# A change to a kernel

A Trainium2 kernel in raw Bass. Each change is traced through the code before it is run; then its result is given, and at the end why.

## The inputs

The reference program's inputs, by name, type and shape:

~~~text
L0_attn_hidden_states: float32 [8, 256, 128]
L0_attn_Wq: float32 [128, 128]
L0_attn_Wk: float32 [128, 128]
L0_attn_Wv: float32 [128, 128]
L0_attn_Wb: float32 [4, 128]
L0_attn_qconv_w: float32 [128, 4]
L0_attn_kconv_w: float32 [128, 4]
L0_attn_vconv_w: float32 [128, 4]
L0_attn_fir_short_w: float32 [4, 32, 3]
L0_attn_fir_long_w: float32 [4, 32, 63]
L0_attn_gate_w1: float32 [256, 160]
L0_attn_gate_b1: float32 [256]
L0_attn_gate_w2: float32 [16, 256]
L0_attn_log_temp: float32 [4]
L0_attn_base_bias: float32 [4, 4]
L0_attn_floor_raw: float32 [4, 4]
L0_attn_onorm_w: float32 [32]
L0_attn_Wo: float32 [128, 128]
L0_ffn_Wg: float32 [128, 8]
L0_ffn_W11: float32 [8, 128, 256]
L0_ffn_W12: float32 [8, 128, 256]
L0_ffn_W2: float32 [8, 256, 128]
~~~

## The kernel

This version passes the check below. Parts that the changes do not touch are left out, as marked.

~~~python
from contextlib import ExitStack
import concourse.bass as bass
from concourse import mybir
F32 = mybir.dt.float32
F32R = mybir.dt.float32r
ALU = mybir.AluOpType
ACT = mybir.ActivationFunctionType
AX = mybir.AxisListType
P = 128
B, L, D = 8, 256, 128
H, DH = 4, 32
C = 32
NPAIR = B // 2
TOK = 2 * L
NT = TOK // P
M = TOK // C
NC = L // C
HB = C // 2
KS, KL = 3, 63
LAGS = 3
NP = 4
HID = 256
E, FF = 8, 256
FC = FF // P
A1_VEC, A2_VEC, MIX_VEC, A1_POOL, B_VEC = 6, 22, 5, 28, 16
PADS_READY, ALL_CONSTS = 7, 33
def gv(*halves):
# ... lines 28 to 41 stand in the diff
        [("gate", 1), ("sig", 1), ("value", 1), ("fuse", 1), ("norm", 0), ("gate", 2)],
        [("sig", 2), ("value", 2), ("gate", 3), ("fuse", 2)], [("g", 0), ("weigh", 0)], [("g", 1), ("mask", 0)],
# ... lines 44 to 55 stand in the diff
    START[at:at] = rest[:count]
    del rest[:count]
for items in SCAN[:-1]:
    if rest and not any(what == "g" for what, _ in items):
        items.append(rest.pop(0))
assert not rest
# ... lines 62 to 70 stand in the diff
for expert in range(E):
    ALONE += [*y(expert), *gv(*(i for i in (2 * expert + 4, 2 * expert + 5) if i < E * FC))]
PATHS = (0, 3, 1, 2)
def build(nc, x, early, taps_row, late, flr, w11, w12, w2, out):
    ctx = ExitStack()
    with ctx:
        def sb(name, *shape):
            return ctx.enter_context(nc.sbuf_tensor(name, [P, *shape], F32))
        def sem(name):
            return ctx.enter_context(nc.semaphore(name))
        def parts(room, *widths):
            at = 0
            for w in widths:
                yield room[:, at:at + w]
                at += w
        x_sb = sb("x_sb", 2 * B, D)
        xnp = sb("xnp", B, KS + L)
        v_hc = sb("v_hc", B, 2 + NC, DH)
        short_hc = sb("short_hc", B * NC, DH)
        long_hc = sb("long_hc", B * NC, DH)
        toep_room = sb("toep_room", DH * LAGS * C)
        toep = toep_room[:, :].rearrange("p (c k) -> p c k", c=DH)
        early_sb = sb("early_sb", D + H + KS)
        wv_sb, wb_sb, fs_sb = parts(early_sb, D, H, KS)
        late_sb = sb("late_sb", 3 * D + 2 * HID + 2 + 2 * H * NP + E + 2 * NP + 2)
        (wq_sb, wk_sb, wo_sb, w1x, w1s, b1_sb, w2r, wg_sb, bias_hc, floor_hc, logt, on_sb) = parts(
            late_sb, D, D, D, HID, HID, 2, 2 * H * NP, E, NP, NP, 1, 1)
        taps_room = sb("taps_room", 3 * 4 * D)
        taps = taps_room[:, :].rearrange("p (k j d) -> p k j d", k=3, j=4)
        wqc, wkc, wvc = sb("wqc", 4, D), sb("wkc", 4, D), sb("wvc", 4, D)
        wbe = sb("wbe", H, C)
        w2e = sb("w2e", 2, H, C)
# ... lines 103 to 109 stand in the diff
        off_up = sb("off_up", DH)
        mh = sb("mh", 64)
        id16 = sb("id16", HB, HB)
        before, after = sb("before", E, E), sb("after", E, E)
        st = sb("st", 3, 2 * B)
        v_room = sb("v_room", 4 * TOK + 8)
        vf = [v_room[:, (TOK + 4) * k:(TOK + 4) * (k + 1)].rearrange("p (b l) -> p b l", b=2) for k in range(2)]
        sf = [v_room[:, TOK * k + 8:TOK * k + TOK + 8].rearrange("p (b l) -> p b l", b=2) for k in (2, 3)]
        qf, kf, tb = sb("qf", M, C), sb("kf", M, C), sb("tb", M, C)
        qk_hc, qk_sq = sb("qk_hc", 2, M, DH), sb("qk_sq", 2, M, DH)
        ss, rn = sb("ss", 2, M), sb("rn", 2, M)
        beta = sb("beta", M, C)
        kn_next = sb("kn_next", M, DH)
        kq_t = sb("kq_t", 2, M, C)
        kb = sb("kb", M, DH)
        nbm = sb("nbm", M, C)
        a_hc, a_t, a_off_t = sb("a_hc", M, C), sb("a_t", M, C), sb("a_off_t", M, C)
        attn_next = sb("attn_next", M, C)
        a_it, t_it, prod = sb("a_it", HB, HB), sb("t_it", HB, HB), sb("prod", HB * HB // 4)
        t16 = sb("t16", M, C)
        kn, q_t, attn_t = (taps_room[:, TOK * k:TOK * k + TOK].rearrange("p (m c) -> p m c", c=C) for k in range(3))
        vb = sb("vb", M, DH)
        t16_t, y_sb = sb("t16_t", M, C), sb("y_sb", M, C)
        t32_t, wneg_t = sb("t32_t", M, C), sb("wneg_t", M, C)
        u_sb, s_sb = sb("u_sb", 2, DH), sb("s_sb", 2, DH)
        delta_hc = sb("delta_hc", M, DH)
        psq = sb("psq", NP, M, DH)
        pcen = toep_room[:, 0:NP * TOK].rearrange("p (a m d) -> p a m d", a=NP, m=M)
        xn = psq[:, :, :, :].rearrange("p a m d -> p (a m d)").rearrange("p (j d) -> p j d", d=D)
        xsq = w2_sb
        pmean, pvar = sb("pmean", NP, M), sb("pvar", NP, M)
        stats, stats_t = sb("stats", M, C), sb("stats_t", M, C)
        hm = sb("hm", 2, TOK)
        lg = sb("lg", M, C)
        lb = sb("lb", M, NP)
        g0, gm, g1, pr = sb("g0", M), sb("gm", M), sb("g1", M), sb("pr", M, NP)
        oh = sb("oh", M, DH)
        o_t = sb("o_t", TOK)
        x1_two = [sb(f"x1_{k}", NT, D) for k in range(2)]
        cen2 = sb("cen2", NT, D)
        sq2 = psq[:, NP - 1, :, :].rearrange("p m d -> p (m d)").rearrange("p (j d) -> p j d", d=D)
        st2 = sb("st2", 4, NT)
        x2t, x2_hi, x2_lo = sb("x2t", TOK), sb("x2_hi", TOK), sb("x2_lo", TOK)
        rs, rt, ru = sb("rs", NT, E), sb("rt", NT, E), sb("ru", NT, E)
        cmp, cmq = (lg[:, M // 2 * k:M // 2 * k + M // 2, :].rearrange("p m t -> p (m t)").rearrange(
            "p (j e f) -> p j e f", e=E, f=E) for k in range(2))
        sg = toep_room[:, NP * TOK:(NP + 2) * TOK].rearrange("p (k n) -> p k n", k=2)
        raw = v_room[:, 0:E * FF].rearrange("p (e f) -> p e f", e=E)
        fu = v_room[:, 0:4 * TOK].rearrange("p (k f n) -> p k f n", k=2, f=FC)
        ps = [ctx.enter_context(nc.psum_tensor(f"ps{i}", [P, 512], F32)) for i in range(8)]
        GATE, VALUE, YB = (5, 0), (6, 1), 7
        FIR = (2, 3, 5, 6)
        shear_d = nc.dram_tensor("shear_d", [C, D, LAGS * C], F32).ap()
        a_d = nc.dram_tensor("a_d", [M, P, C], F32).ap()
        t_d = nc.dram_tensor("t_d", [M, P, C], F32).ap()
        names = """early_loaded late_loaded expert_loaded x_first_loaded x_rest_loaded zeros_ready consts_ready pool_consts shear_stored
        toep_loaded t_zeroed w_scaled
        xn_ready xt_done xt_copied v_proj v_silu v_ready short_first short_ready ln_cen ln_sq ln_ms ln_rs
        fir_done long_ready temp_act temp_vec stats_zero
        q_done k_done beta_done q_silu k_silu b_tanh bt_ready qk_ready qk_squared ms_ready rn_ready beta_ready kq_ready
        kb_ready nbm_ready g_done a_ready attn_ready at_ready aoff_ready a_stored a_items t_items t_stored t16_loaded
        moved vb_ready t16t_ready y_done y_ready t32_done t32_ready w_done w_ready u_done s_done o_done
        p_copied delta_ready cen_ready psq_ready stats_ready hmid_done hm_ready lg_done ex_in ex_out mix_ready
        osq_ready om_ready orn_ready mix_vec ot_ready wo_done x1_ready
        b_cen b_sq b_ms b_rs xn2_ready x2t_done x2t_ready x2_split w_split raw_loaded r_done r_in r_ex gate_done val_done sg_ready fu_ready
# ... lines 175 to 178 left out
        def freed(eng, name, value):
            if value > 0:
                eng.wait_ge(s[name], value)
# ... lines 182 to 191 left out
        def pipeline(body):
            for b in range(-1, NPAIR):
                of = [pair if 0 <= pair < NPAIR else None for pair in (b + 2, b + 1, b, b - 1)]
# ... lines 195 to 202 left out
        def _(sp):
# ... lines 204 to 214 left out
            sp.dma_start(t_d.rearrange("m p j -> p m j"), t16[:, :, :]).then_inc(s["t_zeroed"], 16)
# ... lines 216 to 221 left out
            def first(u):
# ... lines 223 to 237 left out
                sp.dma_start(t16[:, :, :], t_d.rearrange("m p j -> p m j")).then_inc(s["t16_loaded"], 16)
            first(0)
            sp.wait_ge(s["v_ready"], NPAIR)
            sp.wait_ge(s["short_ready"], NPAIR)
            sp.dma_start(raw, w11.rearrange("e d f -> d e f")).then_inc(s["raw_loaded"], 16)
            for u in range(1, NPAIR):
                first(u)
        @block.gpsimd
        def _(pool):
# ... lines 247 to 251 left out
            link(pool.memset(ones[:], 1.0))
# ... lines 253 to 256 left out
            link(pool.affine_select(out=ident[:], in_=ones[:], compare_op=ALU.is_equal, fill=0.0, base=0,
                                    pattern=[[-1, P]], channel_multiplier=1))
            pool.memset(t16[:], 0.0).then_inc(s["zeros_ready"], 1)
# ... lines 260 to 268 left out
                link(pool.affine_select(out=neg_low[q, :], in_=neg_low[q, :], compare_op=ALU.is_gt, fill=0.0,
                                        base=0, pattern=[[-1, C]], channel_multiplier=1))
                link(pool.affine_select(out=keep_up[q, :], in_=keep_up[q, :], compare_op=ALU.is_ge, fill=0.0,
                                        base=0, pattern=[[1, C]], channel_multiplier=-1))
                link(pool.affine_select(out=off_up[q, :], in_=off_up[q, :], compare_op=ALU.is_ge, fill=0.0,
                                        base=HB - 1, pattern=[[0, C]], channel_multiplier=-1))
                link(pool.affine_select(out=off_up[q, :], in_=off_up[q, :], compare_op=ALU.is_ge, fill=0.0,
                                        base=-HB, pattern=[[1, C]], channel_multiplier=0))
            link(pool.affine_select(out=before[:], in_=before[:], compare_op=ALU.is_gt, fill=0.0, base=0,
                                    pattern=[[1, E], [-1, E]], channel_multiplier=0))
            link(pool.affine_select(out=after[:], in_=after[:], compare_op=ALU.is_gt, fill=0.0, base=0,
                                    pattern=[[-1, E], [1, E]], channel_multiplier=0))
            link(pool.affine_select(out=id16[:], in_=id16[:], compare_op=ALU.is_equal, fill=0.0, base=0,
                                    pattern=[[1, HB], [-1, HB]], channel_multiplier=0))
            pool.memset(stats[:], 0.0).then_inc(s["consts_ready"], 1)
            def norms(u):
                pool.wait_ge(s["ms_ready"], u + 1)
                pool.tensor_tensor(rn[:, :, :], ss[:, :, :], mh[:, 0:2 * M].rearrange("p (a m) -> p a m", a=2),
                                   ALU.pow).then_inc(s["rn_ready"], 1)
            def first(u):
                chain = chained(pool, "a1_pool", u, A1_POOL)
                pool.wait_ge(s["beta_ready"], u + 1)
                pool.tensor_tensor(nbm[:, :, :], beta[:, :, :], neg_low[:, :].unsqueeze(1).to_broadcast([P, M, C]),
                                   ALU.mult).then_inc(s["nbm_ready"], 1)
                pool.wait_ge(s["at_ready"], u + 1)
                freed(pool, "y_done", u)
                pool.tensor_tensor(a_off_t[:, :, :], a_t[:, :, :], off_up[:, :].unsqueeze(1).to_broadcast([P, M, C]),
                                   ALU.mult).then_inc(s["aoff_ready"], 1)
                pool.wait_ge(s["a_items"], u * 32 + 32)
                freed(pool, "t_stored", u * 32)
                chain(pool.tensor_tensor(t_it[:, :, :], a_it[:, :, :], id16[:, :, :], ALU.add))
                for j in range(1, HB - 1):
                    n = HB - 1 - j
                    pj = prod[:, 0:n * j].rearrange("p (i k) -> p i k", k=j)
                    chain(pool.tensor_tensor(pj, a_it[:, j + 1:HB, j:j + 1].to_broadcast([P, n, j]),
                                             t_it[:, j:j + 1, 0:j].to_broadcast([P, n, j]), ALU.mult))
                    ins = pool.tensor_tensor(t_it[:, j + 1:HB, 0:j], t_it[:, j + 1:HB, 0:j], pj, ALU.add)
                    if j < HB - 2:
                        chain(ins)
                    else:
                        ins.then_inc(s["t_items"], 1)
                chain.end()
            def mix_norm(t):
                pool.wait_ge(s["om_ready"], t + 1)
                pool.tensor_tensor(g1[:, :], gm[:, :], mh[:, 0:M], ALU.pow).then_inc(s["orn_ready"], 1)
            def body(u, t, b, c):
                if b is not None and t is not None:
                    mix_norm(b)
                if b is not None:
                    pool.wait_ge(s["b_ms"], b + 1)
                    pool.tensor_tensor(st2[:, 2, :], st2[:, 1, :], mh[:, 0:NT], ALU.pow).then_inc(s["b_rs"], 1)
                if u is not None:
                    norms(u)
                    first(u)
                if u is None and t is not None:
                    mix_norm(t)
            norms(0)
# ... lines 326 to 332 stand in the diff
            same = [p * E * FC + i - j for j in range(1, p * E * FC + i + 1)]
            same = [g for g in same if bank_of(*divmod(g, E * FC)) == bank_of(p, i)]
            return same[0] + 1 if same else 0
        def out_bank(p, e):
            return (YB, 2)[e % 2] if p == NPAIR - 1 else YB
        OUT_AFTER, X2T_AFTER = 6, 7
        @block.tensor
        def _(pe):
            def heads(bank, col, n, lhs, rhs, **kw):
                for h in range(H):
                    q = slice(C * h, C * h + C)
                    ins = pe.matmul(bank[q, col:col + n], lhs(q), rhs(q), skip_group_check=True, **kw)
                return ins
            def chunks(ms, bank, n, lhs, rhs):
                for m in ms:
                    ins = heads(bank(m), n * m % 512, n, lambda q: lhs(q, m), lambda q: rhs(q, m),
                                start=True, stop=True)
                return ins
            def held():
                pe.wait_ge(s["pool_consts"], PADS_READY)
            pe.wait_ge(s["pool_consts"], PADS_READY)
            def turn(i):
                pe.wait_ge(s["xn_ready"], min(i, 1) + 1)
                for j in range(NT):
                    ins = pe.transpose(ps[i][:, P * j:P * j + P], xn[:, NT * i + j, :], ident[:, :])
                ins.then_inc(s["xt_done"], 1)
            def project_v(i):
                pe.wait_ge(s["w_scaled"], 13)
                pe.wait_ge(s["xt_copied"], i + 1)
                for k in range(4):
                    ins = pe.matmul(ps[4 + i][:, :], wvc[:, k, :], xnp[:, 2 * i:2 * i + 2, k:k + L],
                                    start=(k == 0), stop=(k == 3))
                ins.then_inc(s["v_proj"], 1)
            def conv(u, part):
                if part == 0:
                    pe.wait_ge(s["w_scaled"], 8)
                    freed(pe, "attn_ready", u)
                    if u == NPAIR - 1:
                        pe.wait_ge(s["fu_ready"], 12)
                bank, w, done = ((1, wkc, "k_done"), (0, wqc, "q_done"))[part // 2]
                for k in (part % 2 * 2, part % 2 * 2 + 1):
                    ins = pe.matmul(ps[bank][:, :], w[:, k, :], xnp[:, bass.ds(u * 2, 2), k:k + L],
                                    start=(k == 0), stop=(k == 3))
                if part % 2:
                    ins.then_inc(s[done], 1)
            def project(u):
                for part in range(4):
                    conv(u, part)
            def project_beta(u):
                pe.wait_ge(s["w_scaled"], 9)
                pe.wait_ge(s["k_silu"], u + 1)
                pe.matmul(ps[1][:, :], wbe[:, :, :], xnp[:, bass.ds(u * 2, 2), KS:KS + L],
                          start=True, stop=True).then_inc(s["beta_done"], 1)
            def scores(u1, half):
                if half == 0:
                    held()
                    pe.wait_ge(s["kq_ready"], u1)
                    pe.wait_ge(s["q_silu"], u1)
                    pe.wait_ge(s["b_tanh"], u1)
                ins = chunks(range(8 * half, 8 * half + 8), lambda m: ps[m // 8], 64, lambda q, m: kq_t[q, 0, m, :],
                             lambda q, m: kq_t[q, :, m, :])
                ins.then_inc(s["g_done"], 1)
            def long_filter(c):
                for lag in range(LAGS):
                    ins = heads(ps[FIR[c // 8]], c % 8 * B * NC, B * NC,
                                lambda q: toep[q, c, C * lag:C * lag + C],
                                lambda q: v_hc[q, :, 2 - lag:2 - lag + NC, c],
                                start=(lag == 0), stop=(lag == LAGS - 1))
                if c % 8 == 7:
                    ins.then_inc(s["fir_done"], 1)
            turn(0)
            pe.wait_ge(s["xt_copied"], 1)
            project(0)
            project_v(0)
            project_beta(0)
            pe.wait_ge(s["b_tanh"], 1)
            for i in range(1, NPAIR):
                turn(i)
            project_v(1)
            project_v(2)
            scores(1, 0)
            scores(1, 1)
            project_v(3)
            pe.wait_ge(s["v_ready"], NPAIR)
            pe.wait_ge(s["toep_loaded"], 64)
            for c in range(16):
                long_filter(c)
            project(1)
            pe.wait_ge(s["long_ready"], 2)
            def expert_product(bank, high, low, i):
                cols = (slice(None), i // FC, slice(P * (i % FC), P * (i % FC) + P))
                for k, (a, c) in enumerate(((high, x2_hi), (low, x2_hi), (high, x2_lo))):
                    ins = pe.matmul(bank[:, :], a[cols].bitcast(F32R), c[:, :].bitcast(F32R), start=(k == 0), stop=(k == 2))
                return ins
            def body(u, t, b, c):
                u1 = None if u is None else u + 1
                (t1, t_16) = (None, None) if t is None else (t + 1, t * 16 + 16)
                def gate(i, p=b):
# ... lines 431 to 439 left out
                def value(i, p=b):
                    if p is None:
                        return
                    freed(pe, "fu_ready", units_before(p, i))
                    expert_product(ps[VALUE[bank_of(p, i)]], w12_sb, w12_lo, i).then_inc(s["val_done"], 1)
                def down(e, p=b):
                    if p is None:
                        return
                    pe.wait_ge(s["fu_ready"], p * E * FC + FC * e + FC)
# ... lines 449 to 451 left out
                    if e == OUT_AFTER and p < NPAIR - 1:
                        pe.wait_ge(s["x1_ready"], p + 2)
                    if e == X2T_AFTER and p < NPAIR - 1:
                        pe.wait_ge(s["x2t_ready"], p + 2)
                    freed(pe, "acc_done", p * E + e - (p == NPAIR - 1 and e > 0))
                    for j in range(NT):
                        for f in range(FC):
                            ins = pe.matmul(yb[:, P * j:P * j + P], fu[:, e % 2, f, P * j:P * j + P],
                                            w2_sb[:, FC * e + f, :], start=(f == 0), stop=(f == FC - 1))
                    ins.then_inc(s["y2_done"], 1)
                def later(step):
                    return lambda i: step(i, c)
# ... lines 464 to 466 left out
                def fir(c):
                    if b is None:
                        long_filter(c)
                def hidden_x(_):
# ... lines 471 to 475 left out
                def hidden_s(_):
# ... lines 477 to 482 left out
                def logits(_):
# ... lines 484 to 489 left out
                def output(_):
                    if b is not None:
                        if c is not None:
                            pe.wait_ge(s["acc_done"], c * E + OUT_AFTER)
# ... lines 494 to 498 left out
                def project_qk(part):
                    if b is not None and u is not None:
                        conv(u, part)
# ... lines 502 to 504 left out
                def t16_off(_):
                    if t is not None:
# ... lines 507 to 510 left out
                        chunks(range(M), lambda m: ps[4], 32, lambda q, m: a_off_t[q, m, :],
                               lambda q, m: t16[q, m, :]).then_inc(s["y_done"], 1)
                def t32(_):
# ... lines 514 to 526 left out
                def x2t_turn(_):
                    if b is not None:
                        pe.wait_ge(s["xn2_ready"], b + 1)
                        if c is not None:
                            pe.wait_ge(s["acc_done"], c * E + X2T_AFTER)
# ... lines 532 to 534 left out
                def router(_):
                    if b is not None:
                        pe.wait_ge(s["expert_loaded"], 16)
                        pe.wait_ge(s["x2t_ready"], b + 1)
                        freed(pe, "acc_done", b * E)
                        for j in range(NT):
                            ins = pe.matmul(ps[YB][:, E * j:E * j + E], x2t[:, P * j:P * j + P], wg_sb,
                                            start=True, stop=True)
                        ins.then_inc(s["r_done"], 1)
                steps = {"gate": gate, "value": value, "y": down, "g": g_half, "fir": fir, "hidden_x": hidden_x,
                         "hidden_s": hidden_s, "logits": logits, "out": output, "conv": project_qk, "beta": beta_out,
                         "t16": t16_off, "t32": t32, "w": w, "x2t": x2t_turn, "router": router,
                         "dgate": later(gate), "dvalue": later(value), "dy": later(down)}
                def run(items):
                    for what, i in items:
                        if what in steps:
                            steps[what](i)
                if t is None:
                    return run(ALONE)
                run(START)
                for n in range(NC):
                    if t is not None:
                        held()
                        if n == 0:
                            pe.wait_ge(s["w_ready"], t1)
                            pe.wait_ge(s["vb_ready"], t1)
                            pe.wait_ge(s["moved"], t1)
                        else:
                            pe.wait_ge(s_ready[n - 1], t1)
                        for k in range(2):
                            m = k * NC + n
                            ins = heads(ps[4], DH * k, DH, lambda q: t32_t[q, m, :], lambda q: vb[q, m, :],
# ... lines 567 to 571 left out
                    run(SCAN[2 * n])
# ... lines 573 to 589 left out
                    run(SCAN[2 * n + 1])
                run(TAIL if u is not None else LAST_TAIL)
            pipeline(body)
        @block.scalar
        def _(act):
# ... lines 595 to 600 left out
            for g in range(2):
                act.wait_ge(s["ln_cen"], g + 1)
                act.activation(xsq[:, PARTS[g], :], xn[:, PARTS[g], :], ACT.Square).then_inc(s["ln_sq"], 1)
# ... lines 604 to 616 left out
            def k_silu(u):
                act.wait_ge(s["k_done"], u + 1)
                act.activation(kf[:, :, :], ps[1][:, :].rearrange(bank, m=M), ACT.Silu).then_inc(s["k_silu"], 1)
# ... lines 620 to 622 left out
            def qk_squares(u):
                act.wait_ge(s["qk_ready"], u * 2 + 2)
                act.activation(qk_sq[:, :, :, :], qk_hc[:, :, :, :], ACT.Square).then_inc(s["qk_squared"], 1)
            def project(u):
                k_silu(u)
                q_silu(u)
                qk_squares(u)
            def project_beta(u):
                act.wait_ge(s["beta_done"], u + 1)
                act.activation(tb[:, :, :], ps[1][:, :].rearrange(bank, m=M), ACT.Tanh, scale=0.5).then_inc(s["b_tanh"], 1)
            project(0)
            project_v(0)
            project_beta(0)
            for i in range(1, NPAIR):
                turn(i)
            for i in range(1, NPAIR):
                project_v(i)
            act.wait_ge(s["late_loaded"], 16)
            act.activation(temp[:, 1:2], logt, ACT.Abs).then_inc(s["temp_act"], 1)
            act.wait_ge(s["temp_act"], 1)
            act.activation(temp[:, 2:3], temp[:, 1:2], ACT.Exp, scale=-1.0).then_inc(s["temp_act"], 1)
            act.wait_ge(s["temp_act"], 2)
            act.activation(temp[:, 3:4], temp[:, 2:3], ACT.Ln, bias=1.0).then_inc(s["temp_act"], 1)
            act.activation(floor_hc, floor_hc, ACT.Sigmoid).then_inc(s["temp_act"], 1)
            def long_out(c):
                act.wait_ge(s["fir_done"], c + 1)
                act.activation(long_hc[:, :, 8 * c:8 * c + 8].rearrange("p m c -> p c m"),
                               ps[FIR[c]][:, :].rearrange("p (c m) -> p c m", c=8), ACT.Copy).then_inc(s["long_ready"], 1)
            for c in range(2):
                long_out(c)
            project(1)
            def body(u, t, b, c):
                def gate(i, p=b):
                    if p is None:
                        return
                    act.wait_ge(s["gate_done"], p * E * FC + i + 1)
                    freed(act, "fu_ready", p * E * FC + i - 1)
                    act.activation(sg[:, i % 2, :], ps[GATE[bank_of(p, i)]][:, :], ACT.Silu).then_inc(s["sg_ready"], 1)
                def reload(_):
                    if b is None:
                        act.wait_ge(s["w_split"], 2)
                        act.dma_start(raw, w12.rearrange("e d f -> d e f")).then_inc(s["raw_loaded"], 16)
                def fir(c):
                    if b is None and c % 8 == 7:
                        long_out(c // 8)
                def delta(_):
                    if t is not None:
                        act.wait_ge(s["o_done"], t * NC + NC)
                        act.activation(delta_hc[:, :, :], ps[2][:, :].rearrange("p (m d) -> p m d", m=M),
                                       ACT.Copy).then_inc(s["delta_ready"], 1)
                def square(p):
                    if t is not None:
                        act.wait_ge(s["cen_ready"], t * NP + PATHS.index(p) + 1)
                        act.activation(psq[:, p, :, :], pcen[:, p, :, :], ACT.Square).then_inc(s["psq_ready"], 1)
                def hidden(_):
                    if t is not None:
                        for k in range(2):
# ... lines 680 to 685 stand in the diff
                        act.activation(pr[:, :, :], lb[:, :, :], ACT.Exp, scale=temp[:, 1:2]).then_inc(s["ex_out"], 1)
                def mix_sq(last):
                    pair = mixed(t, b, last)
                    if pair is not None:
                        act.wait_ge(s["mix_ready"], pair + 1)
                        act.activation(psq[:, 0, :, :], oh[:, :, :], ACT.Square).then_inc(s["osq_ready"], 1)
                def moved(_):
                    if t is not None:
                        act.wait_ge(s["attn_ready"], t + 1)
                        act.activation(kn[:, :, :], kn_next[:, :, :], ACT.Copy)
                        act.activation(q_t[:, :, :], kq_t[:, 1, :, :], ACT.Copy)
                        act.activation(attn_t[:, :, :], attn_next[:, :, :], ACT.Copy).then_inc(s["moved"], 1)
                def beside(step):
                    return lambda _: step(u) if b is not None and u is not None else None
                def tanh(_):
                    if u is not None:
                        project_beta(u)
                def y_out(_):
                    if t is not None:
                        act.wait_ge(s["y_done"], t + 1)
                        act.activation(y_sb[:, :, :], ps[4][:, :].rearrange(bank, m=M), ACT.Copy).then_inc(s["y_ready"], 1)
                def w_out(_):
                    if t is not None:
                        act.wait_ge(s["w_done"], t + 1)
                        act.activation(wneg_t[:, :, :], ps[3][:, :].rearrange(bank, m=M), ACT.Copy,
                                       scale=-1.0).then_inc(s["w_ready"], 1)
                def ln_sq(_):
                    if b is not None:
                        act.wait_ge(s["b_cen"], b + 1)
                        act.activation(sq2[:, :, :], cen2[:, :, :], ACT.Square).then_inc(s["b_sq"], 1)
                def x2t_out(_):
                    if b is not None:
                        act.wait_ge(s["x2t_done"], b + 1)
                        act.activation(x2t[:, :], ps[YB][:, :], ACT.Copy).then_inc(s["x2t_ready"], 1)
                def router(_):
# ... lines 721 to 727 stand in the diff
                         "dstore": lambda _: store(c)}
                def run(items):
                    for what, i in items:
                        if what in steps:
                            steps[what](i)
                def store(p):
                    if p is not None:
                        act.wait_ge(s["acc_done"], p * E + E)
                        act.dma_start(out_d[:, bass.ds(p * NT, NT), :], x1_two[p % 2][:, :, :]).then_inc(s["out_stored"], 16)
                if t is None:
                    run(ALONE)
                    return store(b)
                run(START)
                for n in range(NC):
                    if t is not None:
                        act.wait_ge(s["u_done"], t * NC + n + 1)
                        if n:
                            act.wait_ge(s["o_done"], t * NC + n)
                        act.activation(u_sb[:, :, :], ps[4][:, 0:2 * DH].rearrange("p (b d) -> p b d", b=2),
                                       ACT.Copy).then_inc(u_ready[n], 1)
                    run(SCAN[2 * n])
                    if t is not None and n < NC - 1:
                        act.wait_ge(s["s_done"], t * (NC - 1) + n + 1)
                        if n:
                            act.wait_ge(s["o_done"], t * NC + n + 1)
                        act.activation(s_sb[:, :, :], ps[3][:, 0:2 * DH].rearrange("p (b d) -> p b d", b=2),
                                       ACT.Copy).then_inc(s_ready[n], 1)
                    run(SCAN[2 * n + 1])
                run(TAIL if u is not None else LAST_TAIL)
            pipeline(body)
            act.wait_ge(s["out_stored"], 16 * NPAIR)
        @block.vector
        def _(dve):
            def flat(a):
                return a.rearrange("p m c -> p (m c)")
            def scaled(dst, src, k):
                for j in range(4):
                    dve.tensor_tensor(dst[:, j, :], src, taps[:, k, j, :], ALU.mult).then_inc(s["w_scaled"], 1)
            norm = chained(dve, "v_vec", 0, 4 + 2 * NPAIR)
            def centre(g):
                part = PARTS[g]
                xt = x_sb[:, part, :]
                dve.wait_ge(s[("x_first_loaded", "x_rest_loaded")[g]], 16)
                norm(dve.tensor_reduce(st[:, 0, part], xt, AX.X, ALU.add))
                dve.scalar_tensor_tensor(xn[:, part, :], st[:, 0, part].unsqueeze(2).to_broadcast([P, part.stop - part.start, D]),
                                         -1.0 / D, xt, ALU.mult, ALU.add).then_inc(s["ln_cen"], 1)
            def variance(g):
                v = st[:, 1, PARTS[g]]
                dve.wait_ge(s["ln_sq"], g + 1)
                norm(dve.tensor_reduce(v, xsq[:, PARTS[g], :], AX.X, ALU.add))
                dve.tensor_scalar(v, v, 1.0 / D, 1e-5, ALU.mult, ALU.add).then_inc(s["ln_ms"], 1)
            def normal(g):
                part = PARTS[g]
                rows = xn[:, part, :]
                dve.wait_ge(s["ln_rs"], g + 1)
                dve.tensor_tensor(rows, rows, st[:, 2, part].unsqueeze(2).to_broadcast([P, part.stop - part.start, D]),
                                  ALU.mult).then_inc(s["xn_ready"], 1)
            centre(0)
# ... lines 786 to 792 left out
            centre(1)
# ... lines 794 to 806 left out
            def k_hc(u):
                dve.wait_ge(s["k_silu"], u + 1)
# ... lines 809 to 816 left out
            def to_hc(u, chain):
                k_hc(u)
# ... lines 819 to 825 left out
            def normalise(u, chain):
                dve.wait_ge(s["rn_ready"], u + 1)
                freed(dve, "moved", u)
# ... lines 829 to 860 left out
            k_hc(0)
# ... lines 862 to 875 left out
            step = chained(dve, "stats_zero", 0, 7)
            step(dve.tensor_scalar(temp[:, 0:1], logt, 0.0, None, ALU.max))
            step(dve.tensor_tensor(temp[:, 0:1], temp[:, 0:1], temp[:, 3:4], ALU.add))
            step(dve.tensor_scalar(temp[:, 0:1], temp[:, 0:1], 1e-4, None, ALU.add))
            step(dve.reciprocal(temp[:, 1:2], temp[:, 0:1]))
            step(dve.tensor_scalar(floor_hc, floor_hc, 0.05, None, ALU.mult))
            step(dve.tensor_copy(w2e[:, :, :, 0:NP], w2r.rearrange("p (k h j) -> p k h j", k=2, h=H)))
            step(dve.tensor_tensor(wo_sb, wo_sb, on_sb.to_broadcast([P, D]), ALU.mult))
            step.end()
# ... lines 885 to 887 left out
            def body(u, t, b, c):
# ... lines 889 to 896 left out
                def weigh(_):
# ... lines 898 to 902 left out
                    chain_b(dve.tensor_tensor(rt[:, :, :], rt[:, :, :], st2[:, 3, :].unsqueeze(2).to_broadcast([P, NT, E]),
                                              ALU.mult))
                    for j in range(NT):
                        of = rt[:, j:j + 1, :].to_broadcast([P, E, E])
                        oe = rt[:, j, :].unsqueeze(2).to_broadcast([P, E, E])
# ... lines 908 to 911 left out
                    bc = [P, NT, E * E]
# ... lines 913 to 924 left out
                    chain_b(dve.tensor_tensor(rs[:, :, :], rs[:, :, :], st2[:, 3, :].unsqueeze(2).to_broadcast([P, NT, E]),
                                              ALU.mult))
                    chain_b.end()
                def value(i, p=b):
                    if p is None:
                        return
                    e, f = i // FC, i % FC
                    dve.wait_ge(s["sg_ready"], p * E * FC + i + 1)
                    dve.wait_ge(s["val_done"], p * E * FC + i + 1)
                    freed(dve, "y2_done", p * E + e - 1)
                    dve.tensor_tensor(fu[:, e % 2, f, :], sg[:, i % 2, :], ps[VALUE[bank_of(p, i)]][:, :],
                                      ALU.mult).then_inc(s["fu_ready"], 1)
                def down(e, p=b):
# ... lines 938 to 940 left out
                    dve.wait_ge(s["y2_done"], p * E + e + 1)
                    freed(dve, "acc_done", p * E + e)
# ... lines 943 to 960 left out
                def centre(p):
# ... lines 962 to 971 left out
                    dve.tensor_scalar(stats[:, :, 2 * p], pmean[:, p, :], 1.0 / DH, None, ALU.mult)
                def spread(p):
# ... lines 974 to 977 left out
                    chain(dve.tensor_scalar(stats[:, :, 2 * p + 1], pvar[:, p, :], 1.0 / DH, None, ALU.mult))
                def stats_out(_):
                    if t is not None:
                        dve.transpose(flat(stats_t[:, :, :]), flat(stats[:, :, :])).then_inc(s["stats_ready"], 1)
                def exp_in(_):
# ... lines 983 to 991 left out
                def softmax(_):
# ... lines 993 to 1004 left out
                def mix(part):
                    def step(last):
                        pair = mixed(t, b, last)
                        if pair is None:
                            return
                        for p in ((0, 1), (2, 3), ())[part]:
                            weight = pr[:, :, p:p + 1].rearrange("p (b n) i -> p b n i", b=2)
                            ins = dve.tensor_tensor(by_batch(pcen[:, p, :, :]), path(p, pair),
                                                    weight.to_broadcast([P, 2, NC, DH]), ALU.mult)
                        if part < 2:
                            chain_m[last](ins)
                        else:
                            chain_m[last](dve.tensor_tensor(pcen[:, 0:2, :, :], pcen[:, 0:2, :, :], pcen[:, 2:4, :, :],
                                                              ALU.add))
                            dve.tensor_tensor(oh[:, :, :], pcen[:, 0, :, :], pcen[:, 1, :, :],
                                              ALU.add).then_inc(s["mix_ready"], 1)
                    return step
# ... lines 1022 to 1041 left out
                def t16t(_):
                    if t is not None:
                        dve.wait_ge(s["t16_loaded"], t * 16 + 16)
                        dve.transpose(flat(t16_t[:, :, :]), flat(t16[:, :, :])).then_inc(s["t16t_ready"], 1)
                def v_beta(_):
                    if t is not None:
                        dve.tensor_tensor(vb[:, :, :].rearrange("p (b n) d -> p b (n d)", b=2),
# ... lines 1049 to 1051 left out
                def t32_add(_):
# ... lines 1053 to 1057 left out
                def beside(step, *more):
                    return lambda _: step(u, *more) if b is not None and u is not None else None
# ... lines 1060 to 1062 left out
                def ln_cen(_):
# ... lines 1064 to 1069 left out
                def ln_var(_):
# ... lines 1071 to 1074 left out
                def ln_out(_):
# ... lines 1076 to 1079 left out
                def x2_parts(_):
                    if b is not None:
                        dve.wait_ge(s["x2t_ready"], b + 1)
                        freed(dve, "val_done", b * E * FC)
                        dve.tensor_copy(x2_hi[:, :].bitcast(F32R), x2t[:, :]).then_inc(s["x2_split"], 1)
                        dve.wait_ge(s["x2_split"], b * 2 + 1)
                        dve.tensor_tensor(x2_lo[:, :].bitcast(F32R), x2t[:, :], x2_hi[:, :],
                                          ALU.subtract).then_inc(s["x2_split"], 1)
                def router(_):
                    if b is not None:
                        dve.wait_ge(s["r_done"], b + 1)
                        chain_b(dve.tensor_reduce(st2[:, 3, :], ps[YB][:, 0:NT * E].rearrange("p (j e) -> p j e", e=E),
                                                  AX.X, ALU.max))
                        dve.tensor_tensor(rs[:, :, :], ps[YB][:, 0:NT * E].rearrange("p (j e) -> p j e", e=E),
                                          st2[:, 3, :].unsqueeze(2).to_broadcast([P, NT, E]),
# ... lines 1095 to 1103 left out
                steps = {"split": parts_of, "fuse": value, "add": down, "norm": norm, "mask": masked, "weigh": weigh, "centre": centre,
                         "spread": spread, "stats": stats_out, "exp_in": exp_in, "softmax": softmax, "mix0": mix(0),
                         "mix1": mix(1), "mix2": mix(2), "scale0": mean_square, "scale1": scale, "out": output,
                         "t16t": t16t, "vb": v_beta, "t32_add": t32_add, "k_hc": beside(k_hc), "q_hc": beside(q_hc),
                         "norms": beside(norms, first if u is not None else None), "beta_hc": beta_hc, "ln_cen": ln_cen,
                         "ln_var": ln_var, "ln_out": ln_out, "x2t": x2_parts, "router": router,
                         "dfuse": lambda i: value(i, c), "dadd": lambda e: down(e, c)}
                def run(items):
                    for what, i in items:
                        steps.get(what, lambda _: None)(i)
                if t is None:
                    return run(ALONE)
                run(START)
                for items in SCAN:
                    run(items)
                run(TAIL if u is not None else LAST_TAIL)
# ... lines 1120 to 1149 left out
~~~

## The check

Each version is built for the chip and then run in the instruction-level simulator with its race detector on. The run must end, and the outputs must be finite and agree with the reference within bounds. A version can fail by a data race, a semaphore race, a deadlock, NaN or inf, wrong values, a read of memory that it has not written, or a refusal by the build. The simulator fills memory that was never written with NaN and refuses most reads of bytes that still belong to an earlier tile.

## Change 1, to the kernel above

~~~diff
--- before.py
+++ after.py
@@ -28,14 +28,15 @@
     return [(what, i) for i in halves for what in ("gate", "sig", "value", "fuse")]
 def y(e):
     return [("y", e), ("add", e)]
-START = [("conv", 0), ("t16t", 0), ("mix0", 1), ("t16", 0), ("y_out", 0), ("dgate", 12), ("dsig", 12),
-         ("dvalue", 12), ("mix1", 1), ("dfuse", 12), ("dy", 5), ("mix2", 1), ("mix_sq", 1), ("dadd", 5), ("conv", 1),
-         ("k_silu", 0), ("t32", 0), ("scale0", 1), ("vb", 0), ("t32_add", 0), ("moved", 0), ("dgate", 13),
-         ("dsig", 13), ("dvalue", 13), ("dfuse", 13), ("w", 0), ("w_out", 0), ("k_hc", 0), ("conv", 2), ("scale1", 1),
-         ("out", 1), ("dgate", 14), ("dsig", 14), ("dvalue", 14)]
-SCAN = [[("ln_cen", 1), ("ln_sq", 1), ("dy", 6), ("dfuse", 14), ("dgate", 15), ("dsig", 15), ("ln_var", 1),
-         ("dadd", 6), ("conv", 3)],
-        [("dvalue", 15), ("ln_out", 1), ("dfuse", 15)], [("x2t", 1), ("dy", 7), ("dadd", 7)],
+def dgv(i):
+    return [(what, i) for what in ("dgate", "dsig", "dvalue")]
+START = [("t16t", 0), ("conv", 0), ("mix0", 1), ("t16", 0), ("y_out", 0), *dgv(10), ("mix1", 1), ("dfuse", 10),
+         ("k_silu", 0), ("conv", 1), *dgv(11), ("mix2", 1), ("mix_sq", 1), ("dy", 4), ("dfuse", 11), ("scale0", 1),
+         ("t32", 0), ("t32_add", 0), ("vb", 0), ("moved", 0), ("dadd", 4), *dgv(12), ("w", 0), ("w_out", 0),
+         ("k_hc", 0), ("dy", 5), ("dfuse", 12), ("scale1", 1), ("conv", 2), *dgv(13), ("dadd", 5), ("out", 1),
+         ("dfuse", 13)]
+SCAN = [[("ln_cen", 1), ("ln_sq", 1), ("dy", 6), *dgv(14), ("dadd", 6), ("ln_var", 1), ("conv", 3)],
+        [("dfuse", 14), *dgv(15), ("ln_out", 1), ("dfuse", 15)], [("x2t", 1), ("dy", 7), ("dadd", 7)],
         [("q_silu", 0), ("q_hc", 0), ("qk_sq", 0), ("norms", 0)],
         [("router", 1), ("beta", 0), ("tanh", 0), ("beta_hc", 0), ("dstore", 0)],
         [("gate", 0), ("sig", 0), ("value", 0), ("fuse", 0)],
@@ -44,12 +45,12 @@
         [("sig", 3), ("value", 3), ("fuse", 3), ("centre", 0), ("square", 0)],
         [("y", 0), ("add", 0), ("centre", 3), ("spread", 0)], [("gate", 4), ("sig", 4), ("value", 4), ("fuse", 4)],
         [("gate", 5), ("square", 3), ("sig", 5), ("value", 5), ("spread", 3)], [("fuse", 5)],
-        [("gate", 6), ("y", 1), ("add", 1), ("sig", 6), ("value", 6), ("centre", 1), ("square", 1)]]
-TAIL = [("fuse", 6), ("delta", 0), ("gate", 7), ("sig", 7), ("value", 7), ("centre", 2), ("spread", 1), ("fuse", 7),
-        ("square", 2), ("y", 2), ("add", 2), ("hidden_x", 0), ("spread", 2), ("stats", 0), ("gate", 8), ("sig", 8),
-        ("value", 8), ("fuse", 8), ("hidden_s", 0), ("gate", 9), ("sig", 9), ("value", 9), ("fuse", 9), ("gelu", 0),
-        ("y", 3), ("add", 3), ("logits", 0), ("gate", 10), ("sig", 10), ("value", 10), ("exp_in", 0), ("fuse", 10),
-        ("y", 4), ("exp", 0), ("add", 4), ("gate", 11), ("sig", 11), ("value", 11), ("softmax", 0), ("fuse", 11)]
+        [("gate", 6), ("centre", 1), ("sig", 6), ("value", 6), ("square", 1)]]
+TAIL = [("delta", 0), ("fuse", 6), ("centre", 2), ("spread", 1), ("square", 2), ("y", 1), ("gate", 7), ("sig", 7),
+        ("value", 7), ("hidden_x", 0), ("spread", 2), ("fuse", 7), ("stats", 0), ("gate", 8), ("sig", 8),
+        ("gelu_set", 0), ("hidden_s", 0), ("add", 1), ("value", 8), ("y", 2), ("gelu", 0), ("exp_set", 0), ("fuse", 8),
+        ("logits", 0), ("add", 2), ("y", 3), ("gate", 9), ("exp_in", 0), ("exp", 0), ("sig", 9), ("value", 9),
+        ("softmax", 0), ("fuse", 9), ("add", 3)]
 rest = [("fir", channel) for channel in range(DH // 2, DH)]
 for what, count in (("t16", 2), ("t32", 2), ("w", 2)):
     at = START.index((what, 0)) + 1
@@ -62,9 +63,10 @@
 SCAN[6].append(("split", 0))
 SCAN[9].append(("reload", 0))
 SCAN[12].append(("split", 1))
-LAST_TAIL = TAIL + [("mix0", 0), ("gate", 12), ("sig", 12), ("value", 12), ("mix1", 0), ("fuse", 12), ("y", 5),
-                    ("mix2", 0), ("mix_sq", 0), ("add", 5), ("gate", 13), ("sig", 13), ("value", 13), ("scale0", 0),
-                    ("fuse", 13), ("scale1", 0)]
+LAST_TAIL = TAIL + [("mix0", 0), ("gate", 10), ("sig", 10), ("value", 10), ("mix1", 0), ("fuse", 10), ("gate", 11),
+                    ("sig", 11), ("value", 11), ("mix2", 0), ("mix_sq", 0), ("y", 4), ("fuse", 11), ("gate", 12),
+                    ("sig", 12), ("value", 12), ("scale0", 0), ("add", 4), ("fuse", 12), ("y", 5), ("gate", 13),
+                    ("sig", 13), ("value", 13), ("add", 5), ("scale1", 0), ("fuse", 13)]
 ALONE = [("out", 1), ("dgate", 14), ("dsig", 14), ("dvalue", 14), ("ln_cen", 1), ("ln_sq", 1), ("dy", 6),
          ("dfuse", 14), ("dgate", 15), ("dsig", 15), ("dvalue", 15), ("ln_var", 1), ("dadd", 6), ("dfuse", 15),
          ("ln_out", 1), ("x2t", 1), ("dy", 7), ("dadd", 7), ("dstore", 0), ("router", 1), ("weigh", 0), *gv(0, 1, 2, 3)]
@@ -103,7 +105,7 @@
         w11_sb, w12_sb = sb("w11_sb", E, FF), sb("w12_sb", E, FF)
         w11_lo, w12_lo = sb("w11_lo", E, FF), sb("w12_lo", E, FF)
         w2_sb = sb("w2_sb", E * FC, D)
-        temp = sb("temp", 4)
+        temp, table_out = sb("temp", 4), sb("table_out", 2 * NPAIR)
         ones, ident = sb("ones", P), sb("ident", P)
         neg_low = sb("neg_low", DH)
         keep_up = sb("keep_up", DH)
@@ -326,7 +328,7 @@
             first(0)
             pipeline(body)
         def two_banks(p, i):
-            return p >= 2 or 4 <= i < (12, E * FC)[p]
+            return p >= 2 or 4 <= i < (10, E * FC)[p]
         def bank_of(p, i):
             return i % 2 if two_banks(p, i) else 0
         def units_before(p, i):
@@ -680,6 +682,11 @@
                             act.wait_ge(s["hmid_done"], t * 2 + k + 1)
                             act.activation(hm[:, k, :], ps[2 + k][:, :], ACT.Gelu,
                                            bias=b1_sb[:, k:k + 1]).then_inc(s["hm_ready"], 1)
+                def table(k, function):
+                    def step(_):
+                        if t is not None:
+                            act.activation(table_out[:, 2 * t + k:2 * t + k + 1], ones[:, 0:1], function)
+                    return step
                 def exp_in(_):
                     if t is not None:
                         act.wait_ge(s["ex_in"], t + 1)
@@ -721,7 +728,7 @@
                     if b is not None:
                         act.wait_ge(s["r_in"], b + 1)
                         act.activation(rt[:, :, :], rs[:, :, :], ACT.Exp).then_inc(s["r_ex"], 1)
-                steps = {"reload": reload, "sig": gate, "fir": fir, "delta": delta, "square": square, "gelu": hidden, "exp": exp_in,
+                steps = {"reload": reload, "sig": gate, "fir": fir, "delta": delta, "square": square, "gelu": hidden, "exp": exp_in, "gelu_set": table(0, ACT.Gelu), "exp_set": table(1, ACT.Exp),
                          "mix_sq": mix_sq, "moved": moved, "k_silu": beside(k_silu), "q_silu": beside(q_silu),
                          "qk_sq": beside(qk_squares), "tanh": tanh, "y_out": y_out, "w_out": w_out, "ln_sq": ln_sq,
                          "x2t": x2t_out, "router": router, "dsig": lambda i: gate(i, c),
~~~

### Trace

1. Hunks in order.
- Hunk 1 adds `dgv`. It rewrites START, which now carries delayed halves 10 to 13 and `dy` 4 and 5, and SCAN[0] and SCAN[1].
- Hunk 2 rewrites SCAN[15] and TAIL. TAIL now ends at half 9 and `y` 3, and gains `gelu_set` and `exp_set`.
- Hunk 3 rewrites LAST_TAIL, which adds halves 10 to 13 and `y` 4 and 5.
- Hunk 4 adds SBUF tensor `table_out`, [128, 8] fp32.
- Hunk 5 changes `two_banks` for pair 0 from `i < 12` to `i < 10`. This touches GATE (5, 0) and VALUE (6, 1).
- Hunk 6 adds `table(k, function)` on the scalar engine: it reads `ones`, writes `table_out`, and has no semaphore.
- Hunk 7 registers the two new steps.

2. Space and operand of `table_out`. The growth is 8 fp32, 32 bytes per partition. Adding the printed tensors gives 53711 words, about 214.8 kB before the change, against 229376 bytes of active partition, so 32 bytes are not near that figure. The largest column index is 2 * 3 + 1 = 7, inside 8. SBUF input, SBUF output and fp32 are legal for an activation.

3. Who writes `ones` before `table` reads it? `link(pool.memset(ones[:], 1.0))` is early in the pool's constants. `ident` is made from it, and PE waits `pool_consts` at `PADS_READY` before the first transpose. ACT runs `table` in TAIL, long after it has waited `k_done`, `u_done` and others that come from PE after that wait. The read is ordered. Each column of `table_out` is written once and read by nobody, so no hazard arises.

4. Which halves run in which body? `of` is `(b + 2, b + 1, b, b - 1)`, matching `body(u, t, b, c)`.
- b = -1: u = 1, t = 0.
- b = 0: u = 2, t = 1, pair 0 live.
- b = 1: u = 3, t = 2, pair 1 live, c = 0.
- b = 2: u = None, t = 3, c = 1, LAST_TAIL.
- b = 3: t = None, ALONE.

Pair 0 runs halves 0 to 6 in SCAN and 6 to 9 across SCAN[15] and TAIL at b = 0. It runs 10 to 13 in START and 14 and 15 in SCAN[0] and SCAN[1] at b = 1. Pair 2 takes 10 to 13 in LAST_TAIL, then 14 and 15 in ALONE. Each half occurs once and in ascending order.

5. TAIL at b = 0: can PE and DVE block each other?
- DVE `fuse` 6 has e = 3 and needs `y2_done` of 0 * 8 + 3 - 1 = 2, that is `y` 1. PE issues `y` 1 right after value 6; it needs `fu_ready` 4 and `acc_done` 1, the latter from `add` 0 in SCAN[11]. No cycle.
- DVE `fuse` 8 (e = 4) needs `y2_done` 3, that is `y` 2. PE runs gate 8, hidden_s, value 8, `y` 2. `y` 2 needs `fu_ready` 6 and `acc_done` 2. `add` 1 stands before `fuse` 8 in the list, so it has run.
- `y` 3 needs `fu_ready` 8 and `acc_done` 3. `fuse` 7 and `add` 2 both precede anything on DVE that needs `y` 3.
- ACT `sig` 9 needs `fu_ready` 8, which `fuse` 7 gives.

The tail of body 0 therefore runs to its end. `fu_ready` stands at 10 when `fuse` 9 is done.

6. Banks of pair 0's delayed halves. With `i < 10`, halves 10 to 15 of pair 0 use `bank_of` 0, that is banks 5 and 6, because body 1 gives banks 0 and 1 to the convolutions of u = 3. `units_before(0, 10)` looks for the last earlier half in bank index 0, which is half 8, so the count is 9. The bank choice for those halves is consistent. The remaining matter is who keeps the convolutions off banks 0 and 1 until pair 0's halves 5, 7 and 9 have been read.

7. That guard is in PE's `conv`, which no hunk alters:
`if u == NPAIR - 1:` / `pe.wait_ge(s["fu_ready"], 12)`.
NPAIR is 4, so it acts for u = 3 at part 0. `project(1)` in the prologue has u = 1, and the convolutions of body 0 have u = 2. The wait applies only in body 1, through `project_qk`, whose condition `b is not None and u is not None` holds for b = 1, u = 3.

8. What can raise `fu_ready` to 12 by then? Its increment is in DVE `value`: one per half, in `.then_inc(s["fu_ready"], 1)`. Before body 1 the total is 10, from halves 0 to 9 of pair 0. The eleventh and twelfth come from `dfuse` 10 and `dfuse` 11. In the old lists TAIL ended with `fuse` 11, so the count was 12 at that point and the wait was met. That constant fitted the old split at 12; the new split is at 10.

9. Order on PE in body 1. START reads `("t16t", 0), ("conv", 0), ("mix0", 1), ("t16", 0), ("y_out", 0), *dgv(10), ...`. `t16t` is not in PE's `steps`, so PE's first step is `conv` 0, which waits for `fu_ready` 12. The inserted `fir` entries come after `t16`, `t32` and `w`, and do nothing when b is set. PE's `dgate` 10 and `dvalue` 10 stand after `conv` 0 on the same in-order stream; `dgate` 11 comes after `conv` 1.

10. Follow the others. DVE `dfuse` 10 first does `dve.wait_ge(s["sg_ready"], 11)` and then waits `val_done` 11. `sg_ready` 11 comes from ACT `dsig` 10, which waits `gate_done` 11, and that comes from PE's `dgate` 10. `val_done` 11 comes from PE's `dvalue` 10. Both sit behind the blocked `conv` 0. So `fu_ready` stays at 10 and PE waits for 12 for ever. No other printed line increments `fu_ready`.

11. Is another failure met first? Bodies -1 and 0 use START with b or c None, so the `d` steps, the `conv` steps and the mix of b mostly do nothing in -1. Body 0 has c None, so `later` steps return at once, and `conv` there has u = 2 with only the `attn_ready` guard. In SCAN[15] `centre` 1 moved before `sig` 6 and `y` 1 moved to TAIL. The `centre` internals are left out, but `square` 1 still waits `cen_ready` through `PATHS.index(1) + 1 = 3`, and the list order of centres is 0, 3, 1, 2, which matches PATHS. The logits bank and its waits are in lines left out and are not judged.

12. Weighing. The added table activations, the buffer and the bank split close. The wait on `fu_ready` 12 in `conv` for u = 3 is ahead, on its own engine, of the work that would raise the count from 10 to 12. This holds on every schedule, since it is program order on PE. The forecast is a deadlock at the start of body b = 1.

Verdict before the run: it deadlocks (chance of passing: 2 in 100).

### Result

The version deadlocked.

~~~text
DeadlockException: Deadlock detected!
simulate(): machine quiescent with 18 timeline(s) still parked — deadlock:
  Core 0: PE waits for DVE, DVE waits for ACT, ACT waits for PE.
  Core 0: PE is stuck at I-2370 (Matmult, kernel.py:376): fu_ready (Sem200) is 10 and must be >= 12. DVE I-5387 (TensorTensor, kernel.py:942) would add 1, but comes 1 instruction after I-5386, where DVE is stuck; 53 more instructions would add to it.
  Core 0: DVE is stuck at I-5386 (EventSemaphore, just before kernel.py:942): sg_ready (Sem199) is 10 and must be >= 11. ACT I-4570 (Activation, kernel.py:662) would add 1, but comes 2 instructions after I-4567, where ACT is stuck; 53 more instructions would add to it.
  Core 0: ACT is stuck at I-4567 (Activat
~~~

## Trying a fix

Steps 7 to 10 found it: PE is parked in `conv` with `fu_ready` at 10 against 12, and DVE and ACT wait behind it. The message is cut at ACT's wait. The guard must follow the split moved in `two_banks` and ask for 10.

~~~diff
--- before.py
+++ after.py
@@ -371,5 +371,5 @@
                     freed(pe, "attn_ready", u)
                     if u == NPAIR - 1:
-                        pe.wait_ge(s["fu_ready"], 12)
+                        pe.wait_ge(s["fu_ready"], 10)
                 bank, w, done = ((1, wkc, "k_done"), (0, wqc, "q_done"))[part // 2]
                 for k in (part % 2 * 2, part % 2 * 2 + 1):
~~~

`fuse` 9 in TAIL brings the count to 10, so `conv` 0 can start. That count still covers halves 5, 7 and 9, the last of pair 0 in banks 0 and 1; halves 10 to 15 use banks 5 and 6. Tracing START onward, each `dfuse`, `dy` and `dadd` finds its count. What remains is a fault hidden by the deadlock, perhaps at `logits` or `centre`, whose lines are partly left out. Chance of passing: 90 in 100.

The patched version passed the check.

The run confirms that a count of 10 suffices for this check; the patched version was not run on a chip. The patch cures the fault: the wait stays and still covers the last reads of banks 0 and 1 by pair 0. It gives up no overlap and no part of the change. The other hunks passed only together, so none is proven alone. No other printed wait carries the old split. The try's claim that each `dfuse`, `dy` and `dadd` finds its count rests in part on left-out lines of PE's `gate` and of both `down` steps, so for those lines only the run speaks.

## Why change 1 failed

A wait cannot be met by an increment, on any engine, that depends on work behind that wait on the same in-order stream. The rule comes from the code's program order. The old `TAIL`, which ended with `("fuse", 11)`, kept the needed increments ahead of `conv`. A chip would hang as well (not run); the Trainium skill's "Debugging Trainium Hangs" names unsatisfiable semaphore waits as a cause.

The trace in hindsight. The forecast was right, by the true cause. Steps 7 to 10 decided it.

Step 11 is false in "with only the `attn_ready` guard": part 0 also waits for `w_scaled` 8. This changes nothing.

Step 10 followed ACT through `gate_done` and passed over `y_out`, which comes before `dsig` 10 in ACT's list. Its wait for `y_done` depends on PE's `t16`, also behind `conv` 0, so the ring is the same.

Step 11 set the left-out `centre` and logits lines aside. The patched version passed with one number changed, which closes those doubts for the check.

To carry over. When a schedule moves work, recount each hard-coded wait on that work's semaphore. Check that its last needed increment does not depend on instructions behind the wait on the same engine.
